# A change to a kernel

A Trainium2 kernel in raw Bass for eight cores. Each change is traced through the code before it is run; then its result is given, and at the end why.

## The inputs

From the reference program:

~~~python
kernel_name = 'mk_recurrent_d2_jaxref_r8_0f5d6e'
~~~

The reference program's inputs, by name, type and shape, before any split over the cores:

~~~text
L0_attn_x: float32 [2, 1024, 128]
L0_attn_w_qkv: float32 [384, 128]
L0_attn_w_out: float32 [128, 128]
L0_attn_b_out: float32 [128]
L0_ffn_gamma1: float32 [128]
L0_ffn_Wq: float32 [128, 128]
L0_ffn_bq: float32 [128]
L0_ffn_Wdown: float32 [128, 64]
L0_ffn_bdown: float32 [64]
L0_ffn_Wup: float32 [64, 256]
L0_ffn_bup: float32 [256]
L0_ffn_Wo: float32 [128, 128]
L0_ffn_bo: float32 [128]
L0_ffn_gamma2: float32 [128]
L0_ffn_Wg: float32 [128, 8]
L0_ffn_bg: float32 [8]
L0_ffn_We: float32 [8, 128, 128]
L1_attn_Wq: float32 [128, 128]
L1_attn_Aq: float32 [128, 8]
L1_attn_Bq: float32 [8, 128]
L1_attn_Wk: float32 [128, 128]
L1_attn_Ak: float32 [128, 8]
L1_attn_Bk: float32 [8, 128]
L1_attn_Wv: float32 [128, 128]
L1_attn_Av: float32 [128, 8]
L1_attn_Bv: float32 [8, 128]
L1_attn_Wp: float32 [128, 128]
L1_ffn_ln1_g: float32 [128]
L1_ffn_ln1_b: float32 [128]
L1_ffn_w1: float32 [512, 128]
L1_ffn_b1: float32 [512]
L1_ffn_ln2_g: float32 [512]
L1_ffn_ln2_b: float32 [512]
L1_ffn_w2: float32 [128, 512]
L1_ffn_b2: float32 [128]
~~~

## The kernel

This version passes the check below. Parts that the changes do not touch are left out, as marked.

~~~python
import concourse.bass as bass
from concourse import mybir
from contextlib import ExitStack
F32 = mybir.dt.float32
BF16 = mybir.dt.bfloat16
ALU = mybir.AluOpType
ACT = mybir.ActivationFunctionType
AX = mybir.AxisListType
NCORES = 8
B, N, D, H = 2, 1024, 128, 16
HD = D // H
P = 128
NT = N // P
PIECES = 2
QT = PIECES
TP = NT // PIECES
# ... lines 17 to 26 left out
BANK = 512
LIN = BANK // (D + H)
PARTS = 3
BLOCK = PARTS * HD
ROW_ALIBI = PARTS * BLOCK
ROW_MAX = ROW_ALIBI + PARTS
ROWS = ROW_MAX + 2 * PARTS
PASSES = [(0, 0, True), (1, 0, False), (1, 1, True)]
UNITS = len(PASSES) * H
OCT = 8
# ... lines 37 to 44 left out
A_IDENT, A_LIN, A_WQ, A_MASK, A_PICK = 0, P, P + 3 * D, P + 4 * D, P + 4 * D + H
# ... lines 46 to 53 left out
M_IDENT, M_KQ, M_QK = 0, P, P + MASKED
M_COLS = M_QK + W
BIAS_ROWS = 32 * (PARTS - 1) + 1
def need(eng, sem, n):
    if n > 0:
        eng.wait_ge(sem, n)
def mixer_kernel(nc, a, out):
    with ExitStack() as c:
        def sb(name, shape, dt=F32):
            return c.enter_context(nc.sbuf_tensor(name, shape, dt))
        def sem(name):
            return c.enter_context(nc.semaphore(name))
# ... lines 66 to 68 left out
        split_q = nc.dram_tensor("split_q", [QT, PARTS, PARTS, D, P], BF16, kind="Internal").ap()
        split_k = nc.dram_tensor("split_k", [PIECES, PARTS, D, W], BF16, kind="Internal").ap()
# ... lines 71 to 82 left out
        ident = w_a[:, A_IDENT:A_IDENT + P]
# ... lines 84 to 86 left out
        ident_bf = masks[:, M_IDENT:M_IDENT + P]
# ... lines 88 to 144 left out
        parts_q = sb("parts_q", [P, PARTS, QT * P], BF16)
        parts_k = sb("parts_k", [P, PIECES, PARTS, W], BF16)
        b_qkv = sb("b_qkv", [P, 3 * D + E])
        qa = sb("qa", [ROWS, QT, H, P], BF16)
# ... lines 149 to 155 stand in the diff
        rd = sb("rd", [P, H])
        o_first = sb("o_first", [P, H, OUT])
        o_both = sb("o_both", [P, H, OUT])
        o_sb = sb("o_sb", [P, QT, D])
# ... lines 160 to 167 left out
        hmv = sb("hmv", [P, QT, 2])
        hve = sb("hve", [P, QT])
        hrstd = sb("hrstd", [P, QT])
# ... lines 171 to 191 left out
        s_bank = (p_S[:, 0:BANK], p_S[:, BANK:2 * BANK])
        m_bank = (p_M[:, 0:BANK], p_M[:, BANK:2 * BANK])
        x_in = [sem(f"x_in{i}") for i in range(2)]
        wa_in, bq_in, lin_in, wb_in, wc_in, ops_in = sem("wa_in"), sem("bq_in"), sem("lin_in"), sem("wb_in"), sem("wc_in"), sem("ops_in")
        set_ok, set_vg, bias_ok = sem("set_ok"), sem("set_vg"), sem("bias_ok")
        prep_ps, prep_ok, bias_tok, g2_ok, gains_ok = (
            sem("prep_ps"), sem("prep_ok"), sem("bias_tok"), sem("g2_ok"), sem("gains_ok"))
        bns, bna, ve_ok, vr_ok, root = sem("bns"), sem("bna"), sem("ve_ok"), sem("vr_ok"), sem("root")
        nm_ok, nmr_ok, nmr1_ok = sem("nm_ok"), sem("nmr_ok"), sem("nmr1_ok")
        xs_first, xs_ok, xs_T, xT_ok = sem("xs_first"), sem("xs_ok"), sem("xs_T"), sem("xT_ok")
        lq_ps, lkv_ps, mn_ok, ex_ok, ql_ok, vl_ok, kv_ps, bd_ok = (sem(n) for n in (
            "lq_ps", "lkv_ps", "mn_ok", "ex_ok", "ql_ok", "vl_ok", "kv_ps", "bd_ok"))
        nd_ps, den_ok, rden_ok, lin_ok, lin_T_ps, linT_ok, so_ps, so_ok = (sem(n) for n in (
            "nd_ps", "den_ok", "rden_ok", "lin_ok", "lin_T_ps", "linT_ok", "so_ps", "so_ok"))
        projB, qkv_ok, p1_ok, s1_ok, mx_ok, sub_ok, exp_ok, sum_ok, rs_ok, p2_ok, or_ok, on_ok = (sem(n) for n in (
            "projB", "qkv_ok", "p1_ok", "s1_ok", "mx_ok", "sub_ok", "exp_ok", "sum_ok", "rs_ok", "p2_ok", "or_ok", "on_ok"))
        on_T, oT_ok, x2_ps, x2T_ok, ss_ok, r2_ok, root1 = (sem(n) for n in (
            "on_T", "oT_ok", "x2_ps", "x2T_ok", "ss_ok", "r2_ok", "root1"))
        gl_ps, moe_ok, lg_ok, nmx_ok, ge_ok, gr_ok, gc_ok, x2_back, x2_ok, em_ok, acc_ok, th_ok, gate_ok, sg_ok, x1_ok = (
            sem(n) for n in ("gl_ps", "moe_ok", "lg_ok", "nmx_ok", "ge_ok", "gr_ok", "gc_ok",
                             "x2_back", "x2_ok", "em_ok", "acc_ok", "th_ok", "gate_ok", "sg_ok", "x1_ok"))
        w1_v, w1_ps, w1_s = sem("w1_v"), sem("w1_ps"), sem("w1_s")
        st1, ve1_ok, xs1_ok, xs1_T, x1T_ok, v_ps, vg_ok = (sem(n) for n in (
            "st1", "ve1_ok", "xs1_ok", "xs1_T", "x1T_ok", "v_ps", "vg_ok"))
        kq_ps, part1, rest_ok, part2, part3 = (sem(n) for n in ("kq_ps", "part1", "rest_ok", "part2", "part3"))
        stored_q = [sem(f"stored_q{i}") for i in range(QT)]
        stored_k = [sem(f"stored_k{i}") for i in range(PIECES)]
        rows_q = [sem(f"rows_q{i}") for i in range(QT)]
        rows_k = [[sem(f"rows_k{i}_{g}") for g in range(NQ)] for i in range(PIECES)]
# ... lines 221 to 227 stand in the diff
        mall_ok, fac_d, fac_ok, both_ok = sem("mall_ok"), sem("fac_d"), sem("fac_ok"), sem("both_ok")
        of_ps, of_ok, sp_ps, sgy_ok, y1_ok, out_done = (sem(n) for n in (
            "of_ps", "of_ok", "sp_ps", "sgy_ok", "y1_ok", "out_done"))
        scale = float(HD) ** -0.5
        EARLY, LATE, L1W, OPS = 3, 2, 3, 4 + TP
# ... lines 233 to 238 left out
        FIRST_U = 14
        FFN = 2
# ... lines 241 to 245 left out
        def t_group(t):
            return [t < hi for _, hi in T_GROUPS].index(True)
# ... lines 248 to 254 left out
        def split_bank(n):
            return (p_B if n == K1 else s_bank[1])[:, 0:split_width(n)]
        BANK_ORDER = []
        for u in range(UNITS):
            BANK_ORDER.append(("unit", u))
            if u > 0 and u % OCT == 0:
                BANK_ORDER.append(("maxima", u // OCT - 1))
        BANK_ORDER.append(("maxima", UNITS // OCT - 1))
# ... lines 263 to 269 stand in the diff
                before, j = BANK_ORDER[k - 2]
# ... lines 271 to 277 stand in the diff
        @block.sync
        def _(sp):
            x_d = a["x"].rearrange("(k p) d -> p k d", p=P)
            first = GROUPS[0][1]
            sp.dma_start(x_sb[:, 0:first, :], x_d[:, 0:first, :]).then_inc(x_in[0], 16)
            sp.dma_start(down[:], a["down"]).then_inc(wa_in, 16)
            sp.dma_start(x_sb[:, first:NT, :], x_d[:, first:NT, :]).then_inc(x_in[1], 16)
            sp.wait_ge(wa_in, 16 * EARLY)
            sp.wait_ge(x_in[1], 16)
            sp.dma_start(w_b[:], a["w_b"]).then_inc(wb_in, 16)
            sp.dma_start(b_row[:], a["b_row"]).then_inc(wb_in, 16)
            sp.dma_start(w_c[:], a["w_c"]).then_inc(wc_in, 16)
            sp.dma_start(lora[:].rearrange("p a n -> p (a n)"), a["lora"]).then_inc(wc_in, 16)
            sp.dma_start(b_ffn[:], a["b_ffn"].partition_broadcast(P)).then_inc(wc_in, 16)
            masks_d = a["masks"].bitcast(BF16)
            sp.dma_start(ident_bf, masks_d[:, 0:P]).then_inc(ops_in, 16)
            for k in range(TP):
                sp.dma_start(mask_kq[:, AT[k]:AT[k] + WIDTH[k]],
                             masks_d[:, P + k * P + FIRST_Q[k]:P + (k + 1) * P]).then_inc(ops_in, 16)
            sp.dma_start(mask_qk, masks_d[:, P + W:P + 2 * W]).then_inc(ops_in, 16)
            sp.dma_start(ka[ROW_ALIBI:ROWS], a["k_rows"].bitcast(BF16)).then_inc(ops_in, 16)
            sp.dma_start(qa[ROW_ALIBI:ROW_MAX].rearrange("r q h t -> r (q h t)"),
                         a["q_rows"].bitcast(BF16).rearrange("r h n -> r (h n)")).then_inc(ops_in, 16)
            def store_query(qt, part):
                sp.wait_ge((part1, part2, part3)[part], 2 * qt + 1)
                for copy in range(PARTS):
                    sp.dma_start(split_q[qt, part, copy], parts_q[:, part, rows_at(qt)]).then_inc(stored_q[qt], 16)
            def load_query(qt):
                sp.wait_ge(stored_q[qt], 16 * PARTS * PARTS)
                sp.dma_start(qa[0:ROW_ALIBI, qt].rearrange("r h t -> r (h t)"),
                             split_q[qt].rearrange("a c (d h) t -> (a c d) (h t)", d=HD)).then_inc(rows_q[qt], 16)
            def store_key(piece, part):
                sp.wait_ge((part1, part2, part3)[part], 2 * piece + 2)
                sp.dma_start(split_k[piece, part], parts_k[:, piece, part]).then_inc(stored_k[piece], 16)
            def load_key(piece, g):
                sp.wait_ge(stored_k[piece], 16 * PARTS)
                heads = slice(g * QUAD, (g + 1) * QUAD)
                src = split_k[piece].rearrange("a (d h) t -> (a d) h t", d=HD)[:, heads].rearrange("r h t -> r (h t)")
                for block in range(PARTS):
                    dst = ka[block * BLOCK:(block + 1) * BLOCK, piece, heads].rearrange("r h t -> r (h t)")
                    sp.dma_start(dst, src).then_inc(rows_k[piece][g], 16)
            def maxima_rows(oct_):
# ... lines 320 to 328 stand in the diff
            def all_stored():
                sp.wait_ge(out_done, 16 * QT)
            out_t = out.rearrange("(k p) d -> p k d", p=P)
            for part in range(PARTS):
                store_query(0, part)
            load_query(0)
            for part in range(PARTS):
# ... lines 336 to 338 left out
            for part in range(PARTS):
# ... lines 340 to 342 left out
            for part in range(PARTS):
# ... lines 344 to 346 left out
            for oct_ in range(1, UNITS // OCT):
                maxima_rows(oct_)
# ... lines 349 to 352 left out
        def _(v):
# ... lines 354 to 359 left out
            def statistics(group):
# ... lines 361 to 369 left out
                if group > 0:
                    nc.vector.tensor_scalar(nm[:, lo:hi], mv[:, lo:hi, 0], -1.0, None, ALU.mult).then_inc(nm_ok, 1)
# ... lines 372 to 374 left out
                nc.vector.tensor_tensor(vr[:, lo:hi], vr[:, lo:hi], mv[:, lo:hi, 1], ALU.mult).then_inc(vr_ok, 1)
                v.wait_ge(vr_ok, 3 * group + 2)
                nc.vector.tensor_scalar(vr[:, lo:hi], vr[:, lo:hi], RMS_EPS, None, ALU.add).then_inc(vr_ok, 1)
            def normalise(t):
                v.wait_ge(root, 1)
                nc.vector.tensor_scalar(xs[:, t, :], x_sb[:, t, :], mv[:, t, 0:1], rstd[:, t:t + 1],
                                        ALU.subtract, ALU.mult).then_inc(xs_first, 1)
            def fold_weights():
                v.wait_ge(wa_in, 16 * EARLY)
                g1 = cols[:, V_G1:V_G1 + 1]
                nc.vector.tensor_scalar(g2_root[:], cols[:, V_G2:V_G2 + 1], float(D) ** 0.5, None, ALU.mult).then_inc(g2_ok, 1)
                nc.vector.tensor_copy(b_down_rep[:], down[:, 3 * D:3 * D + 1].broadcast_to([L, P])).then_inc(prep_ok, 1)
                nc.vector.tensor_scalar(w_ffn[:, 0:D], w_a[:, A_WQ:A_WQ + D], g1, scale, ALU.mult, ALU.mult).then_inc(prep_ok, 1)
            by_place = lambda ap: ap.rearrange("p (g d) -> p d g", d=HD)
            def folded_weights():
                g1 = cols[:, V_G1:V_G1 + 1]
                v.wait_ge(prep_ps, 1)
                nc.vector.tensor_scalar(w_ffn[:, D:2 * D], p_B[:, 0:D], g1, None, ALU.mult).then_inc(prep_ok, 1)
                nc.vector.tensor_scalar(w_ffn[:, 2 * D:3 * D].rearrange("p (d g) -> p d g", d=HD),
                                        by_place(p_B[:, D:2 * D]), g1, None, ALU.mult).then_inc(prep_ok, 1)
            def token_bias():
                v.wait_ge(bq_in, 16)
                nc.vector.tensor_scalar(b_tok[:, 0:D], b_qkv[:, 0:D], scale, None, ALU.mult).then_inc(bias_tok, 1)
# ... lines 398 to 411 left out
            def key_value_sums():
                v.wait_ge(kv_ps, 1)
                nc.vector.tensor_copy(kv_sum[:], m_bank[1][:, D:D + 1]).then_inc(bd_ok, 1)
                nc.vector.tensor_tensor(bdks[:, 0:D].rearrange("p (h m) -> p h m", m=HD),
                                        m_bank[1][:, 0:D].rearrange("p (h m) -> p h m", m=HD),
                                        head_mask.unsqueeze(2).broadcast_to([P, H, HD]), ALU.mult).then_inc(bd_ok, 1)
                v.wait_ge(bd_ok, 1)
                nc.vector.tensor_scalar(bdks[:, D:D + H], head_mask, kv_sum[:], None, ALU.mult).then_inc(bd_ok, 1)
            def output_bias_parts():
# ... lines 421 to 423 left out
                for part in range(PARTS):
                    row = b_parts[32 * part:32 * part + 1]
                    nc.vector.tensor_copy(row, whole[part].unsqueeze(1).broadcast_to([1, LIN, D])).then_inc(bias_ok, 1)
                    if part + 1 < PARTS:
                        v.wait_ge(bias_ok, 2 * part + 1)
                        nc.vector.tensor_tensor(whole[part + 1], whole[part], row[:, 0], ALU.subtract).then_inc(bias_ok, 1)
                        v.wait_ge(bias_ok, 2 * part + 2)
            def linear_quotients(group):
                lo, hi = LIN_GROUPS[group]
                b, n = group % 2, hi - lo
                nd = s_bank[b][:, 0:n * (D + H)].rearrange("p (j c) -> p j c", c=D + H)
# ... lines 435 to 441 left out
                need(v, so_ps, group - 1)
                for j in range(n):
                    last = nc.vector.tensor_tensor(lin[:, b, j * D:(j + 1) * D].rearrange("p (h m) -> p h m", m=HD),
                                                   nd[:, j, 0:D].rearrange("p (h m) -> p h m", m=HD),
                                                   rden[:, b, j * H:(j + 1) * H].unsqueeze(2).broadcast_to([P, H, HD]),
                                                   ALU.mult)
                last.then_inc(lin_ok, 1)
            def token_qkv(t):
# ... lines 450 to 453 left out
                nc.vector.scalar_tensor_tensor(qkv[:, t % QKV_BUFS, :], p_B[:, 0:3 * D], rms1[:, t:t + 1], b_tok[:, 0:3 * D],
                                               ALU.mult, ALU.add).then_inc(qkv_ok, 1)
# ... lines 456 to 458 left out
            def scores_shift(t):
# ... lines 460 to 462 left out
                nc.vector.tensor_tensor(att[:, t % 2, :].rearrange("p (h g) -> p h g", g=H),
                                        c_sc.rearrange("p (h g) -> p h g", g=H),
                                        mx[:, t % 2, :].unsqueeze(2).broadcast_to([P, H, H]),
                                        ALU.subtract).then_inc(sub_ok, 1)
# ... lines 467 to 478 left out
            def normalise_heads(t):
                v.wait_ge(or_ok, 2 * t + 2)
                v.wait_ge(rs_ok, t + 1)
                need(v, on_T, t - 1)
                nc.vector.tensor_tensor(o_n[:, t % 2, :].rearrange("p (h d) -> p h d", d=HD),
                                        o_ps.rearrange("p (h d) -> p h d", d=HD),
                                        rsum[:, t % 2, :].unsqueeze(2).broadcast_to([P, H, HD]),
                                        ALU.mult).then_inc(on_ok, 1)
            def gate_logits(t):
# ... lines 488 to 490 left out
                nc.vector.scalar_tensor_tensor(lg[:, t % 2, :], c_g, rms2[:, t:t + 1], b_tok[:, 3 * D:3 * D + E],
                                               ALU.mult, ALU.add).then_inc(lg_ok, 1)
# ... lines 493 to 495 left out
            def gate_factor(t):
# ... lines 497 to 499 left out
                need(v, em_ok, t - 1)
                nc.vector.tensor_scalar(wg[:, t % 2, :], ge[:, t % 2, :], gr[:, t % 2, :], rms2[:, t:t + 1],
                                        ALU.mult, ALU.mult).then_inc(gc_ok, 1)
            def combine(t):
                v.wait_ge(em_ok, t + 1)
                v.wait_ge(x2_ok, t + 1)
                need(v, vg_ok, t)
                nc.vector.tensor_reduce(c_acc, em[:, t % 2, :, :], AX.X, ALU.add).then_inc(acc_ok, 1)
            def silu(t):
                v.wait_ge(th_ok, t + 1)
                nc.vector.scalar_tensor_tensor(c_acc, th[:, t % 2, :], 1.0, c_acc, ALU.add, ALU.mult).then_inc(gate_ok, 1)
            def gated(t):
                v.wait_ge(so_ok, t // LIN + 1)
                v.wait_ge(gate_ok, t + 1)
                nc.vector.tensor_tensor(c_acc, so[:, t, :], c_acc, ALU.mult).then_inc(sg_ok, 1)
# ... lines 515 to 524 left out
            def shift1(t):
                v.wait_ge(root1, t + 1)
                nc.vector.tensor_scalar(nmr1[:, t:t + 1], mv1[:, t, 0:1], rstd1[:, t:t + 1], -1.0,
                                        ALU.mult, ALU.mult).then_inc(nmr1_ok, 1)
# ... lines 529 to 532 left out
            def layer1_weights():
                w_qkv = w_c[:, C_QKV:C_QKV + 3 * D]
                v.wait_ge(w1_ps, 1)
                nc.vector.tensor_scalar(mean[:], p_X[:, 0:2], 1.0 / (D * HID), 1e-5, ALU.mult, ALU.max).then_inc(w1_v, 1)
                v.wait_ge(w1_ps, 2)
                nc.vector.scalar_tensor_tensor(w_qkv, p_F[:, 0:3 * D], 2.0, w_qkv, ALU.mult, ALU.add).then_inc(w1_v, 1)
                v.wait_ge(w1_v, 2)
                nc.vector.reciprocal(inv[:], mean[:]).then_inc(w1_v, 1)
            def ternary_weights():
# ... lines 542 to 544 left out
                for n in range(2):
                    nc.vector.tensor_scalar(w[n], w[n], inv[:, n:n + 1], ROUND, ALU.mult, ALU.add).then_inc(w1_v, 1)
                v.wait_ge(w1_v, 6)
                nc.vector.tensor_scalar(both, both, ROUND, -1.0, ALU.subtract, ALU.max).then_inc(w1_v, 1)
                v.wait_ge(w1_v, 7)
                for n in range(2):
                    nc.vector.tensor_scalar(w[n], w[n], 1.0, mean[:, n:n + 1], ALU.min, ALU.mult).then_inc(w1_v, 1)
# ... lines 552 to 555 left out
            def split_rest(n):
                v.wait_ge(part1, n + 1)
                nc.vector.tensor_tensor(split_bank(n), split_bank(n), split_parts(n)[:, 0], ALU.subtract).then_inc(rest_ok, 1)
            def split_last(n):
                parts = split_parts(n)
                v.wait_ge(part2, n + 1)
                nc.vector.tensor_tensor(parts[:, 2], split_bank(n), parts[:, 1], ALU.subtract).then_inc(part3, 1)
            def second_norm_factor():
# ... lines 564 to 566 left out
                nc.vector.tensor_tensor(vr1[:], vr1[:], mv1[:].rearrange("p (q t) c -> p q t c", t=TP)[:, :, 0, 1], ALU.mult).then_inc(vr1_ok, 1)
                v.wait_ge(vr1_ok, 2)
                nc.vector.tensor_scalar(vr1[:], vr1[:], LN_EPS, None, ALU.add).then_inc(vr1_ok, 1)
            def hidden(qt):
# ... lines 571 to 574 left out
                nc.vector.scalar_tensor_tensor(h[:, qt, :], p_X[:], rln1[:, qt:qt + 1],
                                               b_ffn[:, 0:HID], ALU.mult, ALU.add).then_inc(h_ok, 1)
            def hidden_statistics(qt):
                v.wait_ge(gelu_ok, qt + 1)
                nc.vector.bn_stats(hst6[:, qt, :], h[:, qt, :]).then_inc(hst, 1)
                v.wait_ge(hst, 3 * qt + 1)
                nc.vector.bn_aggr(hmv[:, qt, :], hst6[:, qt, :]).then_inc(hst, 1)
                v.wait_ge(hst, 3 * qt + 2)
                nc.vector.tensor_scalar(hve[:, qt:qt + 1], hmv[:, qt, 1:2], LN_EPS, None, ALU.add).then_inc(hst, 1)
            def normalise_hidden(qt):
                v.wait_ge(r_h, qt + 1)
                nc.vector.tensor_scalar(h[:, qt, :], h[:, qt, :], hmv[:, qt, 0:1], hrstd[:, qt:qt + 1],
                                        ALU.subtract, ALU.mult).then_inc(hn_ok, 1)
            def keep_y():
                v.wait_ge(y_ps, 1)
                nc.vector.tensor_tensor(y_sb[:], p_X[:, 0:QT * D].rearrange("p (s d) -> p s d", d=D),
                                        b_ffn[:, HID:HID + D].unsqueeze(1).broadcast_to([P, QT, D]),
                                        ALU.add).then_inc(y_ok, 1)
            def silu_y():
                v.wait_ge(thy_ok, 1)
                nc.vector.scalar_tensor_tensor(gy[:], thy[:], 1.0, y_sb[:], ALU.add, ALU.mult).then_inc(gy_ok, 1)
            def maximum(u):
                n, dst = u // H, m[:, u // H, u % H:u % H + 1]
                v.wait_ge(s_ps, u + 1)
                if PASSES[n][2]:
                    v.wait_ge(s1_ok, NT)
                    nc.vector.tensor_tensor_reduce(masked[:, u % 2, :], unit_bank(u), mask_qk, 1.0, LOWEST, ALU.add, ALU.max,
# ... lines 602 to 620 stand in the diff
                v.wait_ge(mall_ok, 1)
                nc.vector.tensor_tensor(fac[:], m[:, 1:3, :], m_all[:].unsqueeze(1).broadcast_to([P, 2, H]),
                                        ALU.subtract).then_inc(fac_d, 1)
            def divide(qt):
# ... lines 625 to 631 left out
                nc.vector.tensor_tensor(o_sb[:, qt, :].rearrange("p (j d) -> p j d", d=HD), ot[:, :, 0:HD],
                                        rd[:].unsqueeze(2).broadcast_to([P, H, HD]), ALU.mult).then_inc(o_norm, 1)
            def outputs(n):
# ... lines 635 to 638 left out
                if n == 1:
                    nc.vector.tensor_tensor(o_first[:], ot, f, ALU.mult).then_inc(both_ok, 1)
                    return
                nc.vector.tensor_tensor(o_both[:], ot, f, ALU.mult).then_inc(both_ok, 1)
                v.wait_ge(both_ok, 2)
                nc.vector.tensor_tensor(o_both[:], o_both[:], o_first[:], ALU.add).then_inc(both_ok, 1)
            def last_x(qt):
                v.wait_ge(sp_ps, qt + 1)
                v.wait_ge(gy_ok, 1)
                nc.vector.scalar_tensor_tensor(sgy[:, qt, :], p_B[:, 2 * P:3 * P], 0.5, gy[:, qt, :],
                                               ALU.mult, ALU.mult).then_inc(sgy_ok, 1)
                v.wait_ge(sgy_ok, qt + 1)
                nc.vector.tensor_tensor(sgy[:, qt, :], sgy[:, qt, :], x_sb[:, qt * TP, :], ALU.add).then_inc(y1_ok, 1)
# ... lines 652 to 659 stand in the diff
            statistics(0)
            normalise(0)
            normalise(1)
            fold_weights()
# ... lines 664 to 737 left out
            for e in range(UNITS + 12):
# ... lines 739 to 742 left out
                if e == FFN + 2:
                    hidden(0)
                if e == FFN + 4:
                    hidden(1)
                if e == FFN + 7:
                    hidden_statistics(0)
                    hidden_statistics(1)
                if e == FFN + 8:
                    normalise_hidden(0)
                    normalise_hidden(1)
                if e == FFN + 16:
                    keep_y()
                if e == FFN + 20:
                    silu_y()
                u = FIRST_U + e
# ... lines 758 to 764 stand in the diff
                if e == 34:
                    last_x(0)
                if e == 42:
# ... lines 768 to 772 left out
        def _(pe):
# ... lines 774 to 779 left out
            def transposes(group):
                need(pe, xT_ok, group)
                lo, hi = T_GROUPS[group]
                for t in range(lo, hi):
# ... lines 784 to 787 left out
                    nc.tensor.transpose(p_X[:, (t - lo) * P:(t - lo + 1) * P], xs[:, t, :], ident).then_inc(xs_T, 1)
            def linear_projections(chunk):
                pe.wait_ge(xT_ok, chunk + 2)
                pe.wait_ge(lin_in, 16)
                need(pe, ql_ok, 2 * chunk)
                need(pe, vl_ok, chunk)
# ... lines 794 to 806 left out
            def linear_numerators(group):
                lo, hi = LIN_GROUPS[group]
                pe.wait_ge(bd_ok, 3)
                need(pe, so_ok, group - 1)
                for t in range(lo, hi):
                    last = nc.tensor.matmul(s_bank[group % 2][:, (t - lo) * (D + H):(t - lo + 1) * (D + H)],
                                            ql_T[:, rows_at(t)], bdks[:], start=True, stop=True)
                last.then_inc(nd_ps, 1)
            def linear_transposes(group):
                lo, hi = LIN_GROUPS[group]
                pe.wait_ge(lin_ok, group + 1)
                for j in range(hi - lo):
                    last = nc.tensor.transpose(s_bank[group % 2][:, j * P:(j + 1) * P],
                                               lin[:, group % 2, j * D:(j + 1) * D], ident)
                last.then_inc(lin_T_ps, 1)
            def linear_output(group):
# ... lines 823 to 825 left out
                pe.wait_ge(bias_ok, 2 * PARTS - 1)
                nc.tensor.matmul(s_bank[group % 2][:, 0:(hi - lo) * D], ones_bf[:],
                                 b_parts[:, 0:hi - lo, :].rearrange("p j d -> p (j d)"), start=True, stop=False)
                for j in range(hi - lo):
                    last = nc.tensor.matmul(s_bank[group % 2][:, j * D:(j + 1) * D], lin[:, group % 2, j * P:(j + 1) * P],
                                            w_b[:, B_WOUT:B_WOUT + D], start=False, stop=(j == hi - lo - 1))
                last.then_inc(so_ps, 1)
            def project(t):
                pe.wait_ge(xT_ok, t_group(t) + 1)
                pe.wait_ge(prep_ok, 4)
                need(pe, qkv_ok, t)
                need(pe, on_ok, t - 2)
# ... lines 838 to 849 left out
            def transpose_heads(t):
                pe.wait_ge(on_ok, t + 1)
                pe.wait_ge(w1_v, 3)
                need(pe, lg_ok, t)
                need(pe, x2_ok, t)
                nc.tensor.transpose(t_o, o_n[:, t % 2, :], ident).then_inc(on_T, 1)
            def output_projection(t):
# ... lines 857 to 859 left out
                nc.tensor.matmul(t_x2, ident, xT[:, rows_at(t)], start=False, stop=True).then_inc(x2_ps, 1)
# ... lines 861 to 864 left out
            def experts(t):
# ... lines 866 to 868 left out
                need(pe, em_ok, t)
# ... lines 870 to 873 left out
            def back(t):
                pe.wait_ge(x2T_ok, t + 1)
                nc.tensor.transpose(c_x2, x2_T[:, t % 2, :], ident).then_inc(x2_back, 1)
            def sum_scores(t, part):
                pe.wait_ge(p1_ok, 2 * t + part + 1)
                need(pe, sub_ok, t)
                products = prod[:, t % 2, 0, :].rearrange("p (h d g) -> p d h g", h=H, d=HD)
                for d in range(part * HD // 2, (part + 1) * HD // 2):
                    last = nc.tensor.matmul(c_sc.rearrange("p (h g) -> p h g", g=H), ident, products[:, d],
# ... lines 883 to 885 left out
            def transpose1(t):
# ... lines 887 to 889 left out
                need(pe, vg_ok, t)
                nc.tensor.transpose(t_v, xs[:, t, :], ident).then_inc(xs1_T, 1)
# ... lines 892 to 895 left out
            def project_queries(qt):
                pe.wait_ge(so_ok, 2)
                need(pe, part3, 2 * qt)
# ... lines 899 to 901 left out
            def project_keys(piece):
                pe.wait_ge(part3, 2 * piece + 1)
                need(pe, on_ok, NT if piece == 1 else 0)
# ... lines 905 to 917 left out
            def hidden(qt):
# ... lines 919 to 921 left out
                need(pe, h_ok, qt)
                nc.tensor.matmul(p_X[:], x1T[:, rows_at(TP * qt)], w1g[:], start=True, stop=True).then_inc(ph_ok, 1)
            def transpose_hidden(qt):
                pe.wait_ge(h_ok, QT)
                need(pe, hT_ok, qt)
                pe.wait_ge(hn_ok, qt + 1)
                for k in range(HC):
                    last = nc.tensor.transpose(p_X[:, k * P:(k + 1) * P], h[:, qt, k * P:(k + 1) * P], ident)
# ... lines 930 to 937 left out
            def unit_scores(u):
# ... lines 939 to 941 left out
                pe.wait_ge(rows_k[piece][head // QUAD], 16 * PARTS)
                pe.wait_ge(ops_in, 16 * OPS)
                pe.wait_ge(so_ok, len(LIN_GROUPS))
                pe.wait_ge(part3, Q1 + 1)
                wait_bank(pe, "unit", u)
# ... lines 947 to 956 stand in the diff
                rows = ROW_MAX + PARTS * (1 + piece)
                pe.wait_ge(m_in[u // OCT], 16 * PARTS)
                if u < 2:
                    pe.wait_ge(em_ok, NT)
                elif u < SPREAD + 2:
# ... lines 962 to 968 stand in the diff
                    nc.tensor.matmul(e_bank(u)[:, 0:MASKED], ident_bf, mask_kq, start=True, stop=False)
                for k in range(TP):
                    at, wide, first = (AT[k], WIDTH[k], FIRST_Q[k]) if causal else (k * P, P, 0)
# ... lines 972 to 975 left out
            def values(q):
# ... lines 977 to 982 left out
                need(pe, o_evac, q)
# ... lines 984 to 991 left out
            def pick_outputs(q):
# ... lines 993 to 995 left out
                need(pe, o_norm, 1 if n == 1 else 0)
                need(pe, both_ok, 1 if n == 2 else 0)
                nc.tensor.matmul(c_out[:, g * QUAD * OUT:(g + 1) * QUAD * OUT], oT[:, q % 2, :], pick,
                                 start=True, stop=True).then_inc(out_ps, 1)
            def last_transpose(qt):
                pe.wait_ge(o_norm, qt + 1)
                pe.wait_ge(part3, K1 + 1)
                need(pe, of_ok, qt)
                nc.tensor.transpose(p_B[:, P:2 * P], o_sb[:, qt, :], ident).then_inc(of_ps, 1)
            def last_projection(qt):
                pe.wait_ge(of_ok, qt + 1)
                need(pe, sgy_ok, qt)
                nc.tensor.matmul(p_B[:, 2 * P:3 * P], of_T[:, qt, :], w_c[:, C_WP:C_WP + D], start=True, stop=True).then_inc(sp_ps, 1)
            def scores(lo, hi):
                for u in range(lo, hi):
                    unit_scores(u)
                    if u > 0 and u % OCT == 0:
                        transpose_maxima(u // OCT - 1)
# ... lines 1014 to 1084 left out
            for e in range(UNITS + 12):
                if e < UNITS:
                    unit_exponents(e)
                if e >= 5 and (e - 5) % QUAD == 0 and (e - 5) // QUAD < UNITS // QUAD:
                    values((e - 5) // QUAD)
                if e >= 9 and (e - 9) % QUAD == 0 and (e - 9) // QUAD < UNITS // QUAD:
                    pick_outputs((e - 9) // QUAD)
                u = FIRST_U + e
                if u < UNITS:
                    scores(u, u + 1)
                if u == UNITS:
                    transpose_maxima(UNITS // OCT - 1)
                if e in (FFN, FFN + 2):
                    hidden((e - FFN) // 2)
                if e in (FFN + 11, FFN + 13):
                    transpose_hidden((e - FFN - 11) // 2)
                if e == FFN + 15:
# ... lines 1102 to 1108 left out
        def _(s):
# ... lines 1110 to 1121 left out
            def copy_xT(group):
                lo, hi = T_GROUPS[group]
                s.wait_ge(xs_T, hi)
                nc.scalar.copy(xT[:, lo * P:hi * P], p_X[:, 0:(hi - lo) * P]).then_inc(xT_ok, 1)
            def linear_exps(chunk):
                k_ps = p_S[:].rearrange("p (j w d) -> p j w d", j=TP, w=2)
                s.wait_ge(lq_ps, chunk + 1)
                need(s, ql_ok, 2 * chunk)
# ... lines 1130 to 1133 left out
                nc.scalar.copy(vl[:, chunk * TP:(chunk + 1) * TP, 0:D], k_ps[:, :, 1, :]).then_inc(vl_ok, 1)
# ... lines 1135 to 1138 left out
            def copy_linT(group):
                lo, hi = LIN_GROUPS[group]
                s.wait_ge(lin_T_ps, group + 1)
                nc.scalar.copy(lin[:, group % 2, 0:(hi - lo) * P], s_bank[group % 2][:, 0:(hi - lo) * P]).then_inc(linT_ok, 1)
            def keep_so(group):
                lo, hi = LIN_GROUPS[group]
                s.wait_ge(so_ps, group + 1)
                nc.scalar.activation(so[:, lo:hi, :].rearrange("p j d -> p (j d)"), s_bank[group % 2][:, 0:(hi - lo) * D],
# ... lines 1147 to 1156 left out
            def ffn_shifts():
                nc.scalar.copy(be1_rep[:], cols[:, V_LN1B:V_LN1B + 1].broadcast_to([P, P])).then_inc(w1_s, 1)
                s.wait_ge(w1_v, 9)
                nc.scalar.copy(be2_rep[:], cols[:, V_LN2B:V_LN2B + HC].unsqueeze(2).broadcast_to([P, HC, P])).then_inc(w1_s, 1)
# ... lines 1161 to 1170 left out
            def copy_oT(t):
                s.wait_ge(on_T, t + 1)
                need(s, x2_ps, t - 1)
                nc.scalar.copy(o_T[:, t % 2, :], t_o).then_inc(oT_ok, 1)
            def copy_x2T(t):
                s.wait_ge(x2_ps, t + 1)
                need(s, moe_ok, t - 1)
# ... lines 1178 to 1181 left out
                nc.scalar.activation(sq[:], p_F[:, 2 * P:3 * P + 1], ACT.Square, accum_out=ss[:, t:t + 1]).then_inc(ss_ok, 1)
            def keep_x2(t):
                s.wait_ge(x2_back, t + 1)
                need(s, acc_ok, t - 1)
# ... lines 1186 to 1191 stand in the diff
                s.wait_ge(gc_ok, t + 1)
                s.wait_ge(moe_ok, t + 1)
                need(s, acc_ok, t - 1)
# ... lines 1195 to 1198 left out
            def gate_tanh(t):
                s.wait_ge(acc_ok, t + 1)
                need(s, gate_ok, t - 1)
                nc.scalar.activation(th[:, t % 2, :], c_acc, ACT.Tanh, scale=0.5).then_inc(th_ok, 1)
            def copy_x1T(t):
                s.wait_ge(xs1_T, t + 1)
                nc.scalar.copy(x1T[:, rows_at(t)], t_v).then_inc(x1T_ok, 1)
            def copy_values(t):
                s.wait_ge(v_ps, t + 1)
                s.wait_ge(set_vg, 2)
                nc.scalar.copy(vg[:, t, :, 0:HD], c_v.rearrange("p (h d) -> p h d", d=HD)).then_inc(vg_ok, 1)
            def first_part(n):
                s.wait_ge(kq_ps, n + 1)
                nc.scalar.copy(split_parts(n)[:, 0], split_bank(n)).then_inc(part1, 1)
# ... lines 1213 to 1218 stand in the diff
            def copy_hT(qt):
                s.wait_ge(hn_T, qt + 1)
                nc.scalar.copy(hT[:, qt, :], p_X[:]).then_inc(hT_ok, 1)
# ... lines 1222 to 1224 left out
            def exponential(u):
# ... lines 1226 to 1228 left out
                need(s, pv_ps, u // QUAD - 1)
                nc.scalar.activation(pr[:, u % (2 * QUAD), 0:wide], e_bank(u)[:, 0:wide], ACT.Exp).then_inc(e_ok, 1)
            def evacuate(q):
                s.wait_ge(pv_ps, q + 1)
                need(s, out_ps, q - 1)
                nc.scalar.copy(oT[:, q % 2, :], p_F[:, 0:P]).then_inc(o_evac, 1)
# ... lines 1235 to 1237 left out
            def copy_of_T(qt):
                s.wait_ge(of_ps, qt + 1)
                nc.scalar.copy(of_T[:, qt, :], p_B[:, P:2 * P]).then_inc(of_ok, 1)
# ... lines 1241 to 1247 left out
            for n in range(1, STEPS):
# ... lines 1249 to 1266 left out
                if n == 8:
                    second_part(Q0)
                if live(n - 3):
# ... lines 1270 to 1275 stand in the diff
                    copy_x1T(n - 5)
                if live(n - 3):
                    square_x2(n - 3)
# ... lines 1279 to 1300 left out
            first_part(K1)
            second_part(K1)
            for e in range(UNITS + 12):
# ... lines 1304 to 1309 stand in the diff
                    evacuate((e - 6) // QUAD)
                if e in (FFN + 12, FFN + 14):
                    copy_hT((e - FFN - 12) // 2)
                if e == FFN + 17:
# ... lines 1314 to 1320 left out
        def _(g):
# ... lines 1322 to 1325 left out
            def inverse_deviation(group):
# ... lines 1327 to 1333 left out
                nc.gpsimd.tensor_tensor(nmr[:, lo:hi], nm[:, lo:hi], rstd[:, lo:hi], ALU.mult).then_inc(nmr_ok, 1)
# ... lines 1335 to 1338 left out
            def products_qk(t):
                g.wait_ge(qkv_ok, t + 1)
                need(g, s1_ok, t - 1)
# ... lines 1342 to 1344 left out
                for lo in (0, HD // 2):
                    d = slice(lo, lo + HD // 2)
                    nc.gpsimd.tensor_tensor(dst[:, :, d, :], q[:, :, d].unsqueeze(3).broadcast_to([P, H, HD // 2, H]),
                                            k[:, d, :].unsqueeze(1).broadcast_to([P, H, HD // 2, H]), ALU.mult).then_inc(p1_ok, 1)
            def products_av(t, part):
                g.wait_ge(exp_ok, t + 1)
                need(g, or_ok, 2 * (t - 1))
# ... lines 1352 to 1354 left out
                nc.gpsimd.tensor_tensor(prod[:, t % 2, 1, part * HALF:(part + 1) * HALF].rearrange("p (h d g) -> p h d g", g=H, d=HD),
                                        w.unsqueeze(2).broadcast_to([P, half_h, HD, H]),
                                        val.unsqueeze(1).broadcast_to([P, half_h, HD, H]), ALU.mult).then_inc(p2_ok, 1)
# ... lines 1358 to 1363 left out
            def root_second_norm():
                g.wait_ge(vr1_ok, 3)
                nc.gpsimd.tensor_tensor(rln1[:], vr1[:], half[:, 0:QT], ALU.pow).then_inc(r_ln1, 1)
# ... lines 1367 to 1372 stand in the diff
            products_qk(0)
            inverse_rms(1)
            for n in range(1, STEPS):
# ... lines 1376 to 1379 left out
                    root_variance(n - 5)
                if live(n):
                    products_qk(n)
# ... lines 1383 to 1390 stand in the diff
    pieces = [np.arange(N) // W == i for i in range(PIECES)]
    return np.concatenate([np.concatenate([np.flatnonzero(own & p), np.flatnonzero(~own & p)]) for p in pieces])
def constants(core):
# ... lines 1394 to 1405 left out
    for _ in range(PARTS):
        alibi.append(bf16(bias))
        bias = bias - value(alibi[-1])
    alibi = np.stack(alibi).reshape(PARTS, H, PIECES, W).transpose(0, 2, 1, 3)
    own_piece = np.eye(PIECES)[:, None, :, None, None]
    ones = bf16(np.broadcast_to(own_piece, (PIECES, PARTS, PIECES, H, W)).reshape(PIECES * PARTS, PIECES, H, W))
    hidden = np.where(keys[0:W][:, None] > by_tile[0][None, :], -1e30, 0.0)
    return {
# ... lines 1414 to 1416 left out
        "q_rows": bf16(np.ones((PARTS, H, QT * P))),
# ... lines 1418 to 1468 left out
~~~

## The check

Each version is built for the chip and then run in the instruction-level simulator with its race detector on. The run must end, and the outputs must be finite and agree with the reference within bounds. A version can fail by a data race, a semaphore race, a deadlock, NaN or inf, wrong values, a read of memory that it has not written, or a refusal by the build. The simulator fills memory that was never written with NaN and refuses most reads of bytes that still belong to an earlier tile.

## Change 1, to the kernel above

~~~diff
--- before.py
+++ after.py
@@ -149,7 +149,9 @@
         ka = sb("ka", [ROWS, PIECES, H, W], BF16)
         vg = sb("vg", [P, NT, H, 32])
         m = sb("m", [P, len(PASSES), H])
-        mpart = sb("mpart", [OCT, 2, PARTS, P], BF16)
+        mpart = sb("mpart", [P, 2, PARTS, OCT], BF16)
+        mrest = sb("mrest", [P, 2, PARTS, OCT])
+        mrows = sb("mrows", [PARTS * OCT, 2, P], BF16)
         m_all = sb("m_all", [P, H])
         fac = sb("fac", [P, 2, H])
         oT = sb("oT", [P, 2, P])
@@ -221,7 +223,7 @@
         vr1_ok, r_ln1, ph_ok, h_ok, gelu_ok, hst, r_h, hn_ok, hn_T, hT_ok, y_ps, y_ok, thy_ok, gy_ok = (
             sem(n) for n in ("vr1_ok", "r_ln1", "ph_ok", "h_ok", "gelu_ok", "hst", "r_h", "hn_ok", "hn_T", "hT_ok",
                              "y_ps", "y_ok", "thy_ok", "gy_ok"))
-        s_ps, s_max, mrest_ok, mT_ps, mp_ok = (sem(n) for n in ("s_ps", "s_max", "mrest_ok", "mT_ps", "mp_ok"))
+        s_ps, s_max, mrest_ok, mp_ok, mT_ps, mrow_ok = (sem(n) for n in ("s_ps", "s_max", "mrest_ok", "mp_ok", "mT_ps", "mrow_ok"))
         m_in = [sem(f"m_in{i}") for i in range(UNITS // OCT)]
         e_ps, e_ok, pv_ps, o_evac, out_ps, rd_ok, o_norm = (sem(n) for n in (
             "e_ps", "e_ok", "pv_ps", "o_evac", "out_ps", "rd_ok", "o_norm"))
@@ -263,7 +265,7 @@
         def unit_bank(u):
             return s_bank[BANK_ORDER.index(("unit", u)) % 2]
         def maxima_bank(oct_):
-            return s_bank[BANK_ORDER.index(("maxima", oct_)) % 2][0:OCT, 0:P]
+            return s_bank[BANK_ORDER.index(("maxima", oct_)) % 2][0:PARTS * OCT, 0:P // 2].bitcast(BF16)
         def wait_bank(eng, kind, i):
             k = BANK_ORDER.index((kind, i))
             if k >= 2:
@@ -271,7 +273,7 @@
                 if before == "unit":
                     eng.wait_ge(s_max, j + 1)
                 else:
-                    eng.wait_ge(mp_ok, PARTS * (j + 1))
+                    eng.wait_ge(mrow_ok, j + 1)
         SPREAD = UNITS - H + QUAD
         def e_bank(u):
             return m_bank[u % 2] if u < SPREAD else (m_bank + s_bank)[u % 4]
@@ -320,9 +322,9 @@
                 qt, piece, _ = PASSES[oct_ * OCT // H]
                 lo, row = oct_ * OCT % H, ROW_MAX + piece * PARTS
                 for part in range(PARTS):
-                    sp.wait_ge(mp_ok, 3 * oct_ + part + 1)
+                    sp.wait_ge(mrow_ok, oct_ + 1)
                     sp.dma_start(qa[row + part:row + part + 1, qt, lo:lo + OCT],
-                                 mpart[:, oct_ % 2, part, :]).then_inc(m_in[oct_], 16)
+                                 mrows[part * OCT:(part + 1) * OCT, oct_ % 2, :]).then_inc(m_in[oct_], 16)
             def store_output(qt):
                 sp.wait_ge(y1_ok, qt + 1)
                 sp.dma_start(out_t[:, qt, :], sgy[:, qt, :]).then_inc(out_done, 16)
@@ -602,19 +604,6 @@
                                                    dst).then_inc(s_max, 1)
                 else:
                     nc.vector.tensor_reduce(dst, unit_bank(u), AX.X, ALU.max).then_inc(s_max, 1)
-            def minus_maxima(oct_):
-                mT = maxima_bank(oct_)
-                mp = mpart[:, oct_ % 2]
-                v.wait_ge(mT_ps, oct_ + 1)
-                if oct_ >= 2:
-                    v.wait_ge(m_in[oct_ - 2], 16 * PARTS)
-                nc.vector.tensor_scalar(mp[:, 0, :], mT, -1.0, None, ALU.mult).then_inc(mp_ok, 1)
-                v.wait_ge(mp_ok, 3 * oct_ + 1)
-                nc.vector.scalar_tensor_tensor(mT, mT, -1.0, mp[:, 0, :], ALU.mult, ALU.subtract).then_inc(mrest_ok, 1)
-                v.wait_ge(mrest_ok, oct_ + 1)
-                nc.vector.tensor_copy(mp[:, 1, :], mT).then_inc(mp_ok, 1)
-                v.wait_ge(mp_ok, 3 * oct_ + 2)
-                nc.vector.tensor_tensor(mp[:, 2, :], mT, mp[:, 1, :], ALU.subtract).then_inc(mp_ok, 1)
             def piece_factors():
                 v.wait_ge(s_max, UNITS)
                 nc.vector.tensor_tensor(m_all[:], m[:, 1, :], m[:, 2, :], ALU.max).then_inc(mall_ok, 1)
@@ -652,8 +641,6 @@
             def maxima(lo, hi):
                 for u in range(lo, hi):
                     maximum(u)
-                    if u > 0 and u % OCT == 0:
-                        minus_maxima(u // OCT - 1)
             def ahead(n, place):
                 if (n, place) in AHEAD:
                     maxima(*AHEAD[n, place])
@@ -758,7 +745,6 @@
                 if u < UNITS:
                     maxima(u, u + 1)
                 if u == UNITS:
-                    minus_maxima(UNITS // OCT - 1)
                     piece_factors()
                 if e == 23:
                     divide(0)
@@ -947,10 +933,10 @@
                 nc.tensor.matmul(unit_bank(u), qa[0:ROW_MAX, qt, head], ka[0:ROW_MAX, piece, head, :],
                                  start=True, stop=True).then_inc(s_ps, 1)
             def transpose_maxima(oct_):
-                n, lo = oct_ * OCT // H, oct_ * OCT % H
-                pe.wait_ge(s_max, OCT * (oct_ + 1))
+                pe.wait_ge(ops_in, 16 * OPS)
+                pe.wait_ge(mp_ok, oct_ + 1)
                 wait_bank(pe, "maxima", oct_)
-                nc.tensor.transpose(maxima_bank(oct_), m[:, n, lo:lo + OCT], ident).then_inc(mT_ps, 1)
+                nc.tensor.transpose(maxima_bank(oct_), mpart[:, oct_ % 2].rearrange("p r j -> p (r j)"), ident_bf).then_inc(mT_ps, 1)
             def unit_exponents(u):
                 n, head = u // H, u % H
                 qt, piece, causal = PASSES[n]
@@ -962,7 +948,7 @@
                     pe.wait_ge(e_ok, u - 1)
                 elif u < SPREAD + 4:
                     pe.wait_ge(s_max, UNITS)
-                    pe.wait_ge(mp_ok, PARTS * UNITS // OCT)
+                    pe.wait_ge(mrow_ok, UNITS // OCT)
                 else:
                     pe.wait_ge(e_ok, u - 3)
                 if causal:
@@ -1186,6 +1172,7 @@
                 nc.scalar.copy(em[:, t % 2, :, E], c_x2).then_inc(x2_ok, 1)
             def gate_exp(t):
                 s.wait_ge(nmx_ok, t + 1)
+                need(s, gc_ok, t - 1)
                 nc.scalar.activation(ge[:, t % 2, :], lg[:, t % 2, :], ACT.Exp, bias=nmx[:, t % 2, :],
                                      accum_out=gs[:, t % 2, :]).then_inc(ge_ok, 1)
             def weigh_experts(t):
@@ -1213,6 +1200,11 @@
             def second_part(n):
                 s.wait_ge(rest_ok, n + 1)
                 nc.scalar.copy(split_parts(n)[:, 1], split_bank(n)).then_inc(part2, 1)
+            def copy_maxima(oct_):
+                s.wait_ge(mT_ps, oct_ + 1)
+                if oct_ >= 2:
+                    s.wait_ge(m_in[oct_ - 2], 16 * PARTS)
+                nc.scalar.copy(mrows[:, oct_ % 2, :], maxima_bank(oct_)).then_inc(mrow_ok, 1)
             def gelu(qt):
                 s.wait_ge(h_ok, qt + 1)
                 nc.scalar.activation(h[:, qt, :], h[:, qt, :], ACT.Gelu).then_inc(gelu_ok, 1)
@@ -1270,6 +1262,8 @@
                     copy_x2T(n - 3)
                 if n == 10:
                     first_part(Q1)
+                if n == 13:
+                    copy_maxima(0)
                 if n == 4:
                     copy_linT(0)
                 if live(n - 5):
@@ -1304,6 +1298,9 @@
                 if e == FFN + 5:
                     gelu(0)
                     gelu(1)
+                u = FIRST_U + e
+                if u <= UNITS and u % OCT == 0:
+                    copy_maxima(u // OCT - 1)
                 if e < UNITS:
                     exponential(e)
                 if e >= 6 and (e - 6) % QUAD == 0 and (e - 6) // QUAD < UNITS // QUAD:
@@ -1367,6 +1364,22 @@
             def root_hidden(qt):
                 g.wait_ge(hst, 3 * qt + 3)
                 nc.gpsimd.tensor_tensor(hrstd[:, qt:qt + 1], hve[:, qt:qt + 1], half[:, 0:1], ALU.pow).then_inc(r_h, 1)
+            def minus_maxima(oct_):
+                n, lo = oct_ * OCT // H, oct_ * OCT % H
+                mp, rest = mpart[:, oct_ % 2], mrest[:, oct_ % 2]
+                g.wait_ge(s_max, OCT * (oct_ + 1))
+                need(g, mT_ps, oct_ - 1)
+                nc.gpsimd.tensor_scalar(rest[:, 0], m[:, n, lo:lo + OCT], -1.0, None, ALU.mult).then_inc(mrest_ok, 1)
+                g.wait_ge(mrest_ok, 5 * oct_ + 1)
+                nc.gpsimd.tensor_copy(mp[:, 0], rest[:, 0]).then_inc(mrest_ok, 1)
+                g.wait_ge(mrest_ok, 5 * oct_ + 2)
+                nc.gpsimd.tensor_tensor(rest[:, 1], rest[:, 0], mp[:, 0], ALU.subtract).then_inc(mrest_ok, 1)
+                g.wait_ge(mrest_ok, 5 * oct_ + 3)
+                nc.gpsimd.tensor_copy(mp[:, 1], rest[:, 1]).then_inc(mrest_ok, 1)
+                g.wait_ge(mrest_ok, 5 * oct_ + 4)
+                nc.gpsimd.tensor_tensor(rest[:, 2], rest[:, 1], mp[:, 1], ALU.subtract).then_inc(mrest_ok, 1)
+                g.wait_ge(mrest_ok, 5 * oct_ + 5)
+                nc.gpsimd.tensor_copy(mp[:, 2], rest[:, 2]).then_inc(mp_ok, 1)
             inverse_deviation(0)
             inverse_rms(0)
             inverse_deviation(1)
@@ -1383,8 +1396,11 @@
                 if live(n - 3):
                     root_square(n - 3)
             root_second_norm()
+            minus_maxima(0)
             root_hidden(0)
             root_hidden(1)
+            for oct_ in range(1, UNITS // OCT):
+                minus_maxima(oct_)
 def token_order(core):
     import numpy as np
     own = np.arange(N) % SHARE == core % SHARE
~~~

### Trace

1. The hunks in order:
   - `mpart` becomes [P, 2, PARTS, OCT] BF16. `mrest` (fp32) and `mrows` [24, 2, P] BF16 are new.
   - The semaphore list gains `mrow_ok`.
   - `maxima_bank` becomes 24 partitions by 64 fp32 columns of a `p_S` bank, bitcast to 128 BF16 columns.
   - `wait_bank` after a maxima use now waits on `mrow_ok`, j + 1.
   - `maxima_rows` loads from `mrows` after `mrow_ok`.
   - `minus_maxima` leaves the vector queue, with its calls in `maxima` and at u == UNITS.
   - `transpose_maxima` waits `ops_in` and `mp_ok` and transposes `mpart` with `ident_bf`.
   - `unit_exponents` waits `mrow_ok` 6 where it waited `mp_ok` 18.
   - `gate_exp` gains a wait on `gc_ok`.
   - `copy_maxima` is new on the scalar queue, called at n == 13 and in the e loop.
   - `minus_maxima` is new on gpsimd. Call 0 comes after `root_second_norm()`, calls 1 to 5 after both `root_hidden` calls.

2. Space: per partition `mpart` goes from 2·3·128·2 = 1536 bytes to 2·3·8·2 = 96. `mrest` adds 192 and `mrows` 512. The sum shrinks.

3. Is the transpose legal? Input `mpart[:, oct_ % 2]` flattened is [128, 24] BF16. Output is [24, 128] BF16 in 256 bytes of one bank. The Trainium skill's PSUM page says a transpose of 2-byte elements writes aligned pairs correctly when the run has even length and starts on a 4-byte boundary. 128 elements from column 0 meet that. `ident_bf` arrives under `ops_in`, and `pe.wait_ge(ops_in, 16 * OPS)` covers it. The gpsimd operands `m`, `mrest` and `mpart` are all in SBUF, so none touches PSUM. Legal.

4. Do the split values and their row order hold? `rest[:, 0]` = -m, part 0 is its BF16 rounding, `rest[:, 1]` the remainder, part 1 its rounding, and part 2 the rounding of what is left. Between these, `mrest_ok` is waited at 5·oct + 1 to 5·oct + 5. Each oct adds exactly five to it: two tensor ops plus the first multiply on `rest`, and two copies. The sixth instruction increments `mp_ok` instead. For oct 0 the values are 1..5, for oct 1 they are 6..10. The flattening `p r j -> p (r j)` puts part r, place j on output row 8r + j, and the load reads `mrows[part * OCT:(part + 1) * OCT]`. The rows agree.

5. Are the two-slot buffers protected? `mpart` slot oct % 2 is rewritten after `need(g, mT_ps, oct_ - 1)`, so oct 2 waits `mT_ps` 1, the reader of slot 0. `mrows` slot 0 at oct 2 waits `m_in[0]` 48, all three loads. The bank: BANK_ORDER runs units 0..8 at k = 0..8, maxima 0 at k = 9, unit 9 at 10, unit 10 at 11. Unit 10 follows maxima 0 in the same bank and waits `mrow_ok` 1, the scalar read. The maxima at k = 9 follows unit 7 and waits `s_max` 8. These close.

6. Is the wait added to `gate_exp` harmful? At t it asks `gc_ok` t - 1, which `gate_factor(t - 2)` supplies. That is two tiles back, the other use of slot t % 2. The placing of `gate_factor` is left out, but the dependence points backward in tiles.

7. Where does oct 0 sit? PE reaches `transpose_maxima(0)` after unit 8, and gpsimd supplies `mp_ok` 1 only after its whole step loop and `root_second_norm()`, which waits `vr1_ok` 3. The AHEAD placings and the call of `second_norm_factor` are left out, so this stays undecided. It is taken as passing, together with `copy_maxima(0)` at n == 13.

8. Take oct 1 in the e loop. On PE at e = 2, u = 14 + 2 = 16, and `scores(16, 17)` issues `unit_scores(16)` and then, since 16 % 8 == 0, `transpose_maxima(1)`. That instruction stands behind `pe.wait_ge(mp_ok, oct_ + 1)`, i.e. `mp_ok` >= 2. `mp_ok` has one increment per oct, so the second comes from `minus_maxima(1)` on gpsimd.

9. What precedes it on gpsimd? The order printed is `minus_maxima(0)`, `root_hidden(0)`, `root_hidden(1)`, then the loop from 1. `root_hidden(0)` begins with `g.wait_ge(hst, 3 * qt + 3)`, so it needs `hst` 3; `root_hidden(1)` needs 6. `hst` is raised by `hidden_statistics`, three times per call, and those calls are printed under `if e == FFN + 7`, which is e = 9 of the vector loop.

10. Can the vector queue reach e = 9? At e = 2 it runs `maximum(16)`, which waits `s_ps` 17; PE issued unit 16 before the transpose, so that passes. At e = 3 it runs `maxima(17, 18)`, and `maximum(17)` waits `s_ps` >= 18. Unit 17 is issued by PE at e = 3, behind the stopped `transpose_maxima(1)`. Also `hidden(0)` on PE comes after `scores` in e = 2, so the hidden values themselves are not started either.

11. Does any line break the ring? PE waits `mp_ok` 2; gpsimd waits `hst` 3 before it starts `minus_maxima(1)`; vector waits `s_ps` 18 before e = 9; unit 17 is behind PE's wait. Each engine has one instruction stream and a wait holds everything after it in that stream. The scalar queue at e = 2 meets `copy_maxima(1)` with `mT_ps` 2 and stops too, so it cannot help. Before the change `transpose_maxima(1)` waited only `s_max` 16, which vector gives at e = 1, so this dependence through gpsimd is new. The left-out lines sit inside streams whose relevant order is printed.

12. Later places: `copy_maxima` at u = 24, 32, 40, 48 and `mrow_ok` 6 match six octs, and `piece_factors` still follows `s_max` 48. These give no other fault. The ring of steps 8 to 11 holds on every schedule, since it follows from stream order and counts alone. The forecast is that all engines stop around e = 2 or 3, with `mp_ok` at 1 and `hst` at 0.

Verdict before the run: it deadlocks (chance of passing: 3 in 100).

### Result

The version deadlocked.

~~~text
DeadlockException: Deadlock detected!
simulate(): machine quiescent with 15 timeline(s) still parked — deadlock:
  Core 0: PL waits for DVE, DVE waits for PE, PE waits for PL.
  Core 0: PL is stuck at I-3206 (TensorTensor, kernel.py:1366): hst (Sem212) is 0 and must be >= 3. DVE I-828 (BNStats, kernel.py:581) would add 1, but comes 12 instructions after I-806, where DVE is stuck; 5 more instructions would add to it.
  Core 0: D
~~~

## Trying a fix

Step 11 found this ring. PL's own line puts it at `root_hidden(0)`, `hst` 0 against 3; DVE is stopped at I-806, before BNStats I-828. PE's line is cut, likely `transpose_maxima(1)` wanting `mp_ok` 2. `minus_maxima(1)` must precede both `root_hidden` calls.

~~~diff
--- before.py
+++ after.py
@@ -1398,7 +1398,8 @@
             root_second_norm()
             minus_maxima(0)
+            minus_maxima(1)
             root_hidden(0)
             root_hidden(1)
-            for oct_ in range(1, UNITS // OCT):
+            for oct_ in range(2, UNITS // OCT):
                 minus_maxima(oct_)
 def token_order(core):
~~~

`minus_maxima(1)` needs only `s_max` 16, given at e = 1, so PE passes e = 2 and `hst` 6 can follow at e = 9. Oct 2 is first wanted at e = 10, after those statistics, and `normalise_hidden` still finds `root_hidden` ahead of it. The oct order keeps every `mrest_ok` count, and space is unchanged. The remaining risk is a race or wrong value in the new transpose and copies for octs 1 to 5, which the stop hid. Chance of passing: 85 in 100.

The patched version passed the check.

The pass confirms that the new order ends the ring and that the transposes and copies of octs 1 to 5 bring no race or wrong value; the patched version was not run on a chip. It cures the fault and keeps the whole change. `root_hidden` now also stands behind `minus_maxima(1)` in Pool's queue. "Needs only `s_max` 16" omits its `mrest_ok` waits, 6 to 10, which Pool itself supplies. No other printed place needs the mend.

## Why change 1 failed

The rule comes from the code and the message: a wait holds every later instruction of its queue. In the earlier kernel vector ran `minus_maxima(1)` itself, inside `maxima` at e = 2, ahead of `hidden_statistics`.

The Trainium skill's page on debugging hangs names unsatisfiable semaphore waits as a cause of a hang, so a chip would hang too (not run).

The trace in hindsight. The forecast was right, and steps 8 to 10 decided it. Step 7 left oct 0 open because the AHEAD placings are not printed; the first result settles that `minus_maxima(0)` was passed on Pool, since Pool stopped later, in `root_hidden(0)`. Step 6 also leaned on the unprinted placing of `gate_factor`; the added `gate_exp` wait stands untouched in the patched version, which passed.

To carry over. When a computation moves to another engine's queue, check every wait ahead of it there: none may need work that the moved result's consumer has still to release.
